# A change to a kernel

A Trainium2 kernel in Tile. Each change is traced through the code before it is run; then its result is given, and at the end why.

## The inputs

From the reference program:

~~~python
kernel_name = 'mk_xattn_seq_d4_seqx_r4_2b202d'
~~~

The reference program's inputs, by name, type and shape:

~~~text
x: float32 [4, 1024, 256]
ctx_1024: float32 [4, 77, 256]
fside_Bx16xSxS2_0: float32 [4, 16, 1024, 77]
mask_Bx16xSxS2_bk0: bool [4, 16, 1024, 77]
L0_xattn_w_qkv: float32 [256, 768]
L0_xattn_b_qkv: float32 [768]
L0_xattn_w_ckv: float32 [256, 512]
L0_xattn_b_ckv: float32 [512]
L0_xattn_g1: float32 [256]
L0_xattn_be1: float32 [256]
L0_xattn_g2: float32 [256]
L0_xattn_be2: float32 [256]
L0_xattn_gf: float32 [256]
L0_xattn_bf: float32 [256]
L0_xattn_w1: float32 [256, 1024]
L0_xattn_b1: float32 [1024]
L0_xattn_w2: float32 [1024, 256]
L0_xattn_b2: float32 [256]
L1_xattn_norm_w: float32 [256]
L1_xattn_Wq: float32 [256, 256]
L1_xattn_Wkv: float32 [256, 512]
L1_xattn_Wqf: float32 [16, 16]
L1_xattn_Wkf: float32 [16, 16]
L1_xattn_Wwin: float32 [256, 512]
L1_xattn_Wout: float32 [512, 256]
L2_xattn_Wq: float32 [256, 256]
L2_xattn_bq: float32 [256]
L2_xattn_Wk: float32 [256, 256]
L2_xattn_bk: float32 [256]
L2_xattn_Wv: float32 [256, 256]
L2_xattn_bv: float32 [256]
L2_xattn_Wo: float32 [256, 256]
L2_xattn_bo: float32 [256]
L2_xattn_gamma: float32 [256]
L2_xattn_beta: float32 [256]
L3_xattn_wq: float32 [256, 1024]
L3_xattn_wk: float32 [256, 1024]
L3_xattn_wv: float32 [256, 1024]
L3_xattn_wo: float32 [1024, 256]
L3_xattn_norm_w: float32 [256]
~~~

## The kernel

This version passes the check below. Parts that the changes do not touch are left out, as marked.

~~~python
from contextlib import ExitStack
import numpy as np
import concourse.bass as bass
import concourse.tile as tile
from concourse import mybir
from concourse.masks import make_identity
from concourse._compat import with_exitstack
F32 = mybir.dt.float32
U8 = mybir.dt.uint8
BF16 = mybir.dt.bfloat16
AF = mybir.ActivationFunctionType
ALU = mybir.AluOpType
AX = mybir.AxisListType
P = 128
NB, T, D, S = 4, 1024, 256, 77
H, DH, FF = 16, 16, 1024
NT = T // P
HP = 32
HH = H // 2
WIN = 64
HK = H * S
VW, VX = DH + 1, HP - DH - 1
NEG = -1.0e30
SC = 0.25
@with_exitstack
def tile_xattn_seq(ctx: ExitStack, tc: tile.TileContext, d: dict, out: bass.AP):
    nc = tc.nc
    cpool = ctx.enter_context(tc.tile_pool(name="const", bufs=1))
    wpool = ctx.enter_context(tc.tile_pool(name="weights", bufs=1))
    small = ctx.enter_context(tc.tile_pool(name="small", bufs=2))
    first = ExitStack()
    work = first.enter_context(tc.tile_pool(name="work", bufs=2))
    big = ctx.enter_context(tc.tile_pool(name="big", bufs=2, space=bass.MemoryType.PSUM))
    sm = ctx.enter_context(tc.tile_pool(name="sm", bufs=3, space=bass.MemoryType.PSUM))
# ... lines 35 to 54 left out
    def load_ctx(b):
        ct = small.tile([S, D], F32, name="ct", tag="sT")
        nc.sync.dma_start(out=ct, in_=d["ctx_1024"][b])
        pt = sm.tile([P, 2, S], F32, name="pt", tag="sm")
        for c in range(2):
            nc.tensor.transpose(pt[:, c, :], ct[:, c * P : (c + 1) * P], ident[:S, :S])
        nc.vector.tensor_copy(ctxT[:, b], pt)
    def load_plain(w_sb, w_dram):
        nc.sync.dma_start(out=w_sb, in_=w_dram.rearrange("(c p) n -> p c n", p=P))
    def load_padded(w_sb, w_dram):
        st = small.tile([P, 2, D], F32, name="st", tag="sT")
        load_plain(st, w_dram)
        nc.gpsimd.memset(w_sb, 0.0)
        nc.gpsimd.tensor_copy(
            w_sb.rearrange("p c (h r) -> p c h r", r=HP)[:, :, :, 0:DH],
            st.rearrange("p c (h r) -> p c h r", r=DH),
# ... lines 71 to 84 left out
    nc.gpsimd.memset(low, NEG)
# ... lines 86 to 88 left out
    nc.vector.tensor_reduce(
        onecol, ident.rearrange("p (j r) -> p j r", r=HP)[:, :, DH], axis=AX.X, op=ALU.add
# ... lines 91 to 109 left out
    qks = [work.tile([P, 2, T + S], F32, name=f"qk{i}", tag=f"qk{i}", bufs=1) for i in range(3)]
# ... lines 111 to 124 left out
    ctn = work.tile([S, NB - 1, D], F32, name="ctn", tag="hT", bufs=3)
    nc.sync.dma_start(out=ctn, in_=d["ctx_1024"][1:NB].rearrange("b s e -> s b e"))
# ... lines 127 to 129 left out
    for i, key in enumerate(("L2_Wv_t", "L2_Wk_t")):
# ... lines 131 to 139 left out
    for b in range(2, NB):
        load_x(b)
    load3("wq", work, "y", bufs=1)
    def other_contexts():
        for b in range(1, NB):
            pt = sm.tile([P, 2, S], F32, name="pt", tag="sm")
            for c in range(2):
                nc.tensor.transpose(pt[:, c, :], ctn[:, b - 1, c * P : c * P + P], ident[:S, :S])
            nc.vector.tensor_copy(ctxT[:, b], pt)
# ... lines 149 to 152 left out
        ffw[1] = wpool.tile([P, 2, FF], F32, name="w1", tag="s3")
        load_plain(ffw[1], d["L0_xattn_w1"])
    def load_w2():
        row_tile("b2", "r5", d["L0_xattn_b2"])
        ffw[2] = wpool.tile([P, 8, D], F32, name="w2", tag="s4")
        load_plain(ffw[2], d["L0_xattn_w2"])
    load_cols_of(
        ("L0_xattn_gf", 2), ("L0_xattn_bf", 2), ("L0_xattn_b1", 8), ("L1_xattn_norm_w", 2),
        ("L2_xattn_bq", 2), ("L3_xattn_norm_w", 2),
    )
# ... lines 163 to 169 stand in the diff
    mpart = [work.tile([P, 4, 4, 3], F32, name=f"mpart{i}", tag=f"mpart{i}", bufs=1) for i in range(2)]
    vas = [work.tile([P, NT, HH * VW + VX], F32, name=f"va{i}", tag=f"va{i}", bufs=1) for i in range(2)]
    vcs = [work.tile([S, H * VW + VX], F32, name=f"vc{i}", tag=f"vc{i}", bufs=1) for i in range(2)]
    def first_constants():
        clear(qks[0])
        for m in mpart:
            nc.gpsimd.memset(m, NEG)
        nc.gpsimd.tensor_copy(identb, ident)
        nc.gpsimd.memset(maskd, 0.0)
        nc.gpsimd.affine_select(
            out=maskd, in_=maskd, compare_op=ALU.is_ge, fill=NEG, base=0,
# ... lines 181 to 186 left out
    def head_masks():
        nc.gpsimd.memset(hsel, 1.0)
        nc.gpsimd.affine_select(
            out=hsel, in_=hsel, compare_op=ALU.is_ge, fill=0.0, base=0,
            pattern=[[-DH, HH]], channel_multiplier=1,
        )
        nc.gpsimd.affine_select(
            out=hsel, in_=hsel, compare_op=ALU.is_ge, fill=0.0, base=DH - 1,
            pattern=[[DH, HH]], channel_multiplier=-1,
        )
        nc.vector.tensor_reduce(
            hsel4, hsel.rearrange("p (g e) -> p e g", e=4), axis=AX.X, op=ALU.add
        )
    def later_constants():
        clear(qks[1])
        yield
        clear(qks[2])
        yield
        nc.gpsimd.memset(maskw, 0.0)
        nc.gpsimd.affine_select(
            out=maskw, in_=maskw, compare_op=ALU.is_ge, fill=NEG, base=WIN,
            pattern=[[0, 2], [-1, P + WIN]], channel_multiplier=1,
        )
        nc.gpsimd.affine_select(
# ... lines 211 to 218 stand in the diff
        v = v[..., 0:n]
        names = "p t (h r) -> p t h r" if len(v.shape) == 3 else "p (h r) -> p h r"
        return v.rearrange(names, r=VW)[..., 0:DH]
    def inv_std(rs, mv, eps, rms):
        if rms:
            nc.gpsimd.tensor_tensor(rs, mv[:, :, 0], mv[:, :, 0], ALU.mult)
            nc.gpsimd.tensor_tensor(rs, rs, mv[:, :, 1], ALU.add)
            nc.gpsimd.tensor_scalar_add(rs, rs, eps)
        else:
            nc.gpsimd.tensor_scalar_add(rs, mv[:, :, 1], eps)
        nc.gpsimd.tensor_tensor(rs, rs, nhalf, ALU.pow)
    def stats_job(res, src_of, eps, rms):
        st = small.tile([P, NT, 6], F32, name="st6", tag="st6")
        mv = small.tile([P, NT, 2], F32, name="mv", tag="mv", bufs=3)
        rs = small.tile([P, NT], F32, name="rs", tag="rs", bufs=3)
# ... lines 234 to 245 left out
    def normed(dst, src, mv, rs, t):
        if mv is None:
            nc.vector.tensor_scalar(dst, src, rs[:, t : t + 1], None, ALU.mult)
        else:
            nc.vector.tensor_scalar(
                dst, src, mv[:, t, 0:1], rs[:, t : t + 1], ALU.subtract, ALU.mult
            )
    def to_features(xT, src_of, mv, rs, g, be):
        for q in range(2):
            xn = []
            for t in range(4 * q, 4 * q + 4):
# ... lines 257 to 259 left out
                xt = small.tile([P, D], F32, name="xn", tag="xn", bufs=4)
# ... lines 261 to 264 left out
            for c in range(2):
                pt = sm.tile([P, 4, P], F32, name="ptx", tag="sm")
                for i in range(4):
                    nc.tensor.transpose(pt[:, i, :], xn[i][:, c * P : (c + 1) * P], ident)
                dst = xT[:, c, 512 * q : 512 * q + 512]
                src = pt.rearrange("p i n -> p (i n)")
                if g is None:
                    nc.vector.tensor_copy(dst, src)
                elif be is None:
                    nc.vector.tensor_scalar(dst, src, g[:, c : c + 1], None, ALU.mult)
                else:
                    nc.vector.tensor_scalar(
                        dst, src, g[:, c : c + 1], be[:, c : c + 1], ALU.mult, ALU.add
                    )
                yield None
    def project_eight(st, w, half, xT, bias, n):
        for q in range(T // n):
            pp = sm.tile([P, n], F32, name="pp", tag="sm")
            for c in range(2):
                mm(
                    pp, w[:, c, P * half : P * half + P], xT[:, c, n * q : n * q + n],
                    start=(c == 0), stop=(c == 1),
                )
            o = st[:, n * q : n * q + n]
            if bias is None:
                nc.scalar.copy(o, pp)
            else:
                nc.scalar.activation(o, pp, AF.Identity, bias=bias, scale=1.0)
            yield
    def spread(dst, st, g):
        for j in range(4):
            r = slice(64 * g + DH * j, 64 * g + DH * j + DH)
            nc.sync.dma_start(out=dst[HP * j : HP * j + DH], in_=st[r, :])
    def stage():
        return [
            work.tile([P, NT, P], F32, name="st8", tag="lw", bufs=4).rearrange("p t n -> p (t n)")
            for _ in range(2)
        ]
    def project_values(dst, xT, w, col0, brow):
        for q in range(4):
            pv = sm.tile([P, 2, P], F32, name="ppv", tag="sm")
            for i in range(2):
                t = 2 * q + i
                for c in range(2):
                    mm(
                        pv[:, i, :], xT[:, c, P * t : P * t + P], w[:, c, col0 : col0 + P],
# ... lines 311 to 313 left out
            i4 = pv.rearrange("p t (h r) -> p t h r", r=DH)
            if brow is None:
                nc.vector.tensor_copy(o, i4)
            else:
                bb = brow[:, col0 : col0 + P].rearrange("p (h r) -> p h r", r=DH)
                nc.vector.tensor_tensor(
                    o, i4, bb.unsqueeze(1).to_broadcast([P, 2, HH, DH]), ALU.add
# ... lines 321 to 335 left out
    def normalise(pv, dst_of, eps):
        n = pv.shape[1]
        rec = small.tile([P, n], F32, name="rec", tag="rec", bufs=4)
# ... lines 339 to 346 left out
    class Job:
        def __init__(self, gen, n, a=0.0, b=1.0, rest=False, us=0.0):
            self.gen, self.n, self.a, self.b, self.did, self.rest = gen, n, a, b, 0, rest
            self.us = us
        def late(self, share):
            want = self.n * min(1.0, max(0.0, (share - self.a) / (self.b - self.a)))
            return want - self.did
        def piece(self):
            self.did += 1
            return next(self.gen, StopIteration) is not StopIteration
        def run(self, share):
            while self.late(share) > 1e-6:
                if not self.piece():
                    break
        def end(self):
            self.run(1.0)
            if self.rest:
                for _ in self.gen:
                    pass
    def gap(share, jobs):
# ... lines 367 to 372 left out
        for j in jobs:
            if not j.us:
                j.run(share)
    def fill(share, jobs, until):
        while True:
            due = [(j.late(share) * j.us, -i) for i, j in enumerate(jobs) if j.us and j.did < j.n]
# ... lines 379 to 382 left out
            if late < 2.0 * j.us + 1.0 and put[0] + 0.5 * j.us > until:
# ... lines 384 to 391 left out
    def burst(parts):
        rows = [it.matmuls(p, ps) for it, p, ps in parts]
# ... lines 394 to 398 left out
        for it, p, ps in parts:
            it.take(p, ps)
    def pair_tile():
        return big.tile([P, 2, 512], F32, name="ps", tag="big")
    def step(items, jobs):
# ... lines 404 to 415 left out
        work = sum(j.n * j.us for j in jobs)
        if work:
            reads = [0.3 + n * (0.1 + c / 455.0) - f / 600.0 for *_, n, c, f in bursts]
            lo, hi = -3.0, 30.0
            for _ in range(40):
                more = (lo + hi) / 2
                if sum(max(0.0, r + more) for r in reads) > work:
# ... lines 423 to 428 left out
        total, at, left = sum(needs), 0.0, 0.0
# ... lines 430 to 445 left out
    def maxima_into(qT, q0, m):
# ... lines 447 to 450 left out
        nc.vector.tensor_tensor(qs, pm.rearrange("p i n -> p (i n)"), qs, ALU.add)
    def extra_of(m):
        return m.rearrange("p i (j r) -> p i j r", r=HP)[:, :, :, DH]
    def settle(pv, dst_of, eps, then=None):
        sT = small.tile([P, 512], F32, name="sT", tag="sT")
        nc.scalar.copy(sT, pv)
        def rest():
            pt = sm.tile([P, 4, 4, HP], F32, name="pt4", tag="sm")
            for i in range(4):
                nc.tensor.transpose(
                    pt[:, i].rearrange("p j r -> p (j r)"), sT[:, P * i : P * i + P], ident
                )
            rec = small.tile([P, 4, 4], F32, name="rec4", tag="rec4")
            if eps is None:
                nc.vector.reciprocal(rec, pt[:, :, :, DH])
            else:
# ... lines 467 to 473 stand in the diff
        defer(1, rest)
    sums_in = {}
    class Max0:
        def __init__(self, u, segs, last):
            self.u, self.segs, self.last, self.own = u, segs, last, None
            if isinstance(segs, int):
                self.own = segs
                self.segs = [
                    (t, 0, S + P * t, S + P * t + P) for t in range(4 * segs, 4 * segs + 4)
                ]
            self.cols = sum(k1 - k0 for _, _, k0, k1 in self.segs)
        def matmuls(self, p, ps):
            u = self.u
            heads = tuple(enumerate((2 * p, 2 * p + 1)))
            rounds, o = [], 0
            for t, _, k0, k1 in self.segs:
                qs = slice(P * t, P * t + P)
                rounds.append([
                    ((ps[:, i, o : o + k1 - k0], u["qT"][rows_of(j), qs],
                      u["kT"][rows_of(j), k0:k1]), dict(start=(o == 0), stop=True))
# ... lines 494 to 496 left out
            if self.own is not None:
                rounds.append([
                    ((ps[:, i], identb, maskd.rearrange("p k n -> p (k n)")),
                     dict(start=False, stop=True))
                    for i in range(2)
                ])
            return rounds
        def take(self, p, ps):
            o = 0
            if self.own is not None:
                nc.vector.tensor_reduce(
                    mpart[self.own][:, :, 2 * p : 2 * p + 2, 0].rearrange("p t j -> p j t"),
                    ps.rearrange("p j (t n) -> p j t n", n=P), axis=AX.X, op=ALU.max,
                )
            for t, ci, k0, k1 in self.segs if self.own is None else ():
                bl, i = divmod(t, 4)
                w = k1 - k0
                nc.vector.tensor_reduce(
                    mpart[bl][:, i, 2 * p : 2 * p + 2, ci], ps[:, :, o : o + w],
                    axis=AX.X, op=ALU.max,
                )
                o += w
            if self.last is not None and p:
                u, bl = self.u, self.last
                m = mrow[bl]
                nc.vector.tensor_reduce(
                    extra_of(m), mpart[bl], axis=AX.X, op=ALU.max, negate=True
                )
                def into():
                    maxima_into(u["qT"], 512 * bl, m)
                    u["maxed"].add(bl)
# ... lines 528 to 533 left out
    def maxima0(u):
        return [Max0(u, segs, {4: 0, 10: 1}.get(i)) for i, segs in enumerate(MAX0)]
    class Sum0:
        def __init__(self, u, bl, kts, last):
            self.u, self.bl, self.kts, self.last = u, bl, kts, last
# ... lines 539 to 547 left out
        def matmuls(self, p, ps):
            u, n, rounds = self.u, self.n, []
            assert self.bl in u["maxed"]
            for kt, a, q, w in self.places():
                k0 = 0 if kt < 0 else S + P * kt
                q += 512 * self.bl
                rounds.append([
                    ((ps[:n, i, a : a + w], u["kT"][rows_of(j), k0 : k0 + n],
                      u["qT"][rows_of(j), q : q + w]), {})
                    for i, j in enumerate((2 * p, 2 * p + 1))
                ])
            return rounds
        def take(self, p, ps):
            if self.pe is None:
                self.pe = work.tile([P, 4, 512], F32, name="pe", tag="pe")
            o, n, k = self.lo, self.n, len(self.kts)
            pp = self.pe[:, 2 * p : 2 * p + 2]
            nc.scalar.activation(pp[:n, :, o:512], ps[:n, :, o:512], AF.Exp, scale=SC)
# ... lines 566 to 571 left out
        def sums(self):
            u, bl, n = self.u, self.bl, self.n
            quad = u["quad"]
            if self.kts[0] < 0:
                sums_in[0] = pvp.tile([P, 512], F32, name="pv0", tag="pv")
            pv = sums_in[0]
            for kt, a, q, w in self.places():
                for j in range(4):
                    if kt < 0:
                        lv = u["vc"][:, VW * (4 * quad + j) :]
                    else:
                        lv = u["va"][:, kt, VW * (4 * (quad % 2) + j) :]
                    mm(
                        pv[rows_of(j), q : q + w], lv[:, 0:HP], self.pe[:n, j, a : a + w],
# ... lines 586 to 596 stand in the diff
            Sum0(u, bl, kts, kts == (4 * bl + 2,)) for bl in range(2)
            for kts in ((-1,), *((kt,) for kt in range(4 * bl + 1)), (4 * bl + 1, 4 * bl + 3), (4 * bl + 2,))
        ]
    shared = {}
    made = []
    def new_unit(b, quad):
        qk = qks[len(made) % 3]
        made.append(quad)
        nc.sync.dma_start(
            out=qk[DH::HP, 0, 0:T].rearrange("p (i n) -> p i n", n=P),
            in_=zrow.unsqueeze(1).to_broadcast([4, NT, P]),
        )
        return dict(b=b, quad=quad, qT=qk[:, 0, :], kT=qk[:, 1, :], maxed=set())
    def heads0(b, half, dst):
        def begin(quad):
            u = dst[0, b, quad] = new_unit(b, quad)
            u["va"], u["vc"] = vas[half], vcs[b % 2]
            spread(u["kT"][:, 0:S], shared["kc", b][:, half, :], quad % 2)
            return u["qT"], u["kT"][:, S:]
        sts = stage()
        to = begin(2 * half)
        xT = shared["xT0", b]
        for k in range(2):
            yield from project_eight(
                sts[k], wqk0[:, k], half, xT, bqk0[:, 2 * k + half : 2 * k + half + 1], D
            )
            spread(to[k][:, 0:T], sts[k], 0)
        to = begin(2 * half + 1)
        for k in range(2):
            spread(to[k][:, 0:T], sts[k], 1)
        yield
    def stats0(b):
        res = shared["st0", b] = []
        yield from stats_job(res, lambda t: xs[b][:, t, :], 1e-5, False)
    def features0(b):
        xT = shared["xT0", b] = work.tile([P, 2, T], F32, name="xT0", tag="xT")
        mv, rs = shared["st0", b]
        yield from to_features(
            xT, lambda t: xs[b][:, t, :], mv, rs, cols["L0_xattn_g1"], cols["L0_xattn_be1"]
        )
    def values0(b, half):
        yield from project_values(vas[half], shared["xT0", b], wv0, P * half, rows["bv0"])
    def context0(b):
# ... lines 640 to 646 left out
        kc = shared["kc", b] = work.tile([P, 2, S], F32, name="kc", tag="kc", bufs=1)
        nc.vector.tensor_tensor(
            kc, pk, bck0.unsqueeze(2).to_broadcast([P, 2, S]), ALU.add
# ... lines 650 to 653 left out
    def ffn_norms(b):
        x = xs[b]
        y = shared["y", b] = work.tile([P, NT, D], F32, name="y", tag="y", bufs=1)
        res = []
        yield from stats_job(res, lambda t: x[:, t, :], 1e-5, False)
        mv, rs = res
        for t in range(NT):
            normed(y[:, t, :], x[:, t, :], mv, rs, t)
            nc.gpsimd.tensor_tensor(y[:, t, :], y[:, t, :], rows["g2"], ALU.mult)
            nc.gpsimd.tensor_tensor(y[:, t, :], y[:, t, :], rows["be2"], ALU.add)
            yield
        res = shared["sty", b] = []
        yield from stats_job(res, lambda t: y[:, t, :], 1e-5, False)
    def ffn_features(b):
        y = shared["y", b]
        yT = shared["yT", b] = work.tile([P, 2, T], F32, name="yT", tag="xT")
        mv, rs = shared["sty", b]
        yield from to_features(
            yT, lambda t: y[:, t, :], mv, rs, cols["L0_xattn_gf"], cols["L0_xattn_bf"]
        )
    def ffn(b):
        x, yT = xs[b], shared["yT", b]
        hs = {}
        for q in range(5):
            for half in range(2):
                if q < 4:
                    h = hs[q, half] = work.tile([P, 4, D], F32, name="hT", tag="hT", bufs=3)
                    for f in range(4):
                        ph = sm.tile([P, D], F32, name="ph", tag="sm")
                        fs = slice(P * (4 * half + f), P * (4 * half + f + 1))
                        for c in range(2):
                            mm(
                                ph, ffw[1][:, c, fs], yT[:, c, D * q : D * q + D],
                                start=(c == 0), stop=(c == 1),
                            )
                        nc.vector.tensor_scalar(
                            h[:, f, :], ph,
                            cols["L0_xattn_b1"][:, 4 * half + f : 4 * half + f + 1], None, ALU.add,
                        )
                        if half and f == 3:
                            for k in range(2):
                                nc.scalar.activation(hs[q, k], hs[q, k], AF.Gelu)
                        yield
                if q and half == 0:
                    h2 = [hs.pop((q - 1, k)) for k in range(2)]
                    for i in range(2):
                        xq = x[:, 2 * q - 2 + i, :]
                        n = D if whole else P
                        for a in range(0, D, n):
                            po = sm.tile([P, n], F32, name="po", tag="sm")
                            for f in range(8):
                                mm(
                                    po, h2[f // 4][:, f % 4, P * i : P * i + P],
                                    ffw[2][:, f, a : a + n], start=(f == 0), stop=(f == 7),
                                )
                            nc.vector.tensor_tensor(xq[:, a : a + n], po, xq[:, a : a + n], ALU.add)
                            if a + n == D:
                                nc.gpsimd.tensor_tensor(xq, xq, rows["b2"], ALU.add)
                            for _ in range(n // 64):
                                yield
    NS = NB * S
# ... lines 715 to 718 left out
    HALF, DIAG = HH * S * P, S * P + DH
# ... lines 720 to 740 left out
    def values2():
# ... lines 742 to 748 left out
        for b in range(NB):
# ... lines 750 to 754 left out
            for e in range(2):
                to = kept_v[b, e].rearrange("(j x) -> j x", x=DIAG)[:, 0 : S * P]
# ... lines 757 to 773 left out
    def folded(dst, pairs, act):
        for heads, lhs, rhs in pairs:
            for at, lo in ((0, 0), (P, P), (NS - P, 2 * P)):
                hi = at + P
                us = place(2, 512).rearrange("p (e n) -> p e n", e=2)
# ... lines 779 to 781 left out
                for e in range(2):
                    evict(us[:, e, :], pu[e], act or e == 0)
                b = lo // S
                while lo < hi:
                    n = min(hi, S * b + S) - lo
                    nc.sync.dma_start(
                        out=dst[b, heads, lo - S * b : lo - S * b + n, :].rearrange("e s n -> s e n"),
                        in_=us[lo - at : lo - at + n],
# ... lines 790 to 792 left out
    def heads3(key):
        kv = shared[key] = [
            work.tile([P, 3, NS], F32, name="kv3", tag="hT", bufs=3) for _ in range(3)
# ... lines 796 to 799 left out
    def keys3():
        for f in range(8):
            for c in range(2):
                pg = [sm.tile([P, NS], F32, name="pg", tag="sm") for _ in range(2)]
                for e in range(2):
                    r = slice(64 * e, 64 * e + 64)
                    mm(
                        pg[e], l3["wq"][r, f, P * c : P * c + P], shared["wk"][f // 3][r, f % 3, :],
# ... lines 808 to 814 left out
    def folded3():
        two = [slice(0, 64), slice(64, P)]
        yield from folded(
# ... lines 818 to 825 left out
    l1 = {}
    def load_wout():
        l1["wout"] = wpool.tile([P, 4, D], F32, name="wout", tag="s7")
        load_plain(l1["wout"], d["L1_xattn_Wout"])
    def feature_weights():
        wf = small.tile([DH, 2, 4, HP], F32, name="wf", tag="sT")
        nc.gpsimd.memset(wf, 0.0)
        for i, key in enumerate(("L1_Wkf_t", "L1_Wqf_t")):
            for j in range(4):
                nc.sync.dma_start(out=wf[:, i, j, 0:DH], in_=d[key])
# ... lines 836 to 840 left out
        l1["wf"] = cpool.tile([P, P], F32, name="wfd")
        nc.gpsimd.memset(l1["wf"], 0.0)
        for j in range(4):
            nc.vector.tensor_copy(l1["wf"][rows_of(j), rows_of(j)], pf[rows_of(j), rows_of(j)])
        yield
    def load1():
        w = plain_pair("w1q")
        l1["wq"], l1["wwk"] = w[:, 0], w[:, 1]
        w = wpool.tile([P, 2048], F32, name="w1v", tag="s2")
        l1["wk"] = w[:, 0:1024].rearrange("p (c n) -> p c n", c=2)
        l1["wv"] = w[:, 1024:1536].rearrange("p (c n) -> p c n", c=2)
        l1["wwv"] = w[:, 1536:2048].rearrange("p (c n) -> p c n", c=2)
        load_padded(l1["wk"], d["L1_xattn_Wkv"][:, 0:256])
        load_plain(l1["wq"], d["L1_xattn_Wq"])
        load_plain(l1["wwk"], d["L1_xattn_Wwin"][:, 0:256])
        load_plain(l1["wv"], d["L1_xattn_Wkv"][:, 256:512])
        load_plain(l1["wwv"], d["L1_xattn_Wwin"][:, 256:512])
    class Max1:
        cols = 384
        def __init__(self, u, w):
            self.u, self.w = u, w
        def matmuls(self, p, ps):
            u, w = self.u, self.w
            rounds = []
            for i in range(2):
                t = 2 * w + i
                cuts = ((P * t - WIN, P * t + P, 0),) if t else ((0, WIN, 0), (0, P, WIN))
                for k0, k1, o in cuts:
                    rounds.append([
                        ((ps[:, e, 256 * i + o : 256 * i + o + k1 - k0],
                          u["qT"][rows_of(j), P * t : P * t + P], u["kT"][rows_of(j), k0:k1]),
# ... lines 872 to 892 stand in the diff
                    u["maxed"].add(bl)
                defer(1, into)
    def head_cols(u, key, bl):
        quad = u["quad"]
        return shared[key, u["b"], quad // 2][:, 4 * bl : 4 * bl + 4, 64 * (quad % 2) :][
            :, :, 0:64
        ].rearrange("p t (j r) -> p t j r", r=DH)
    class Lin1:
        cols = 512
        def __init__(self, u, bl):
            self.u, self.bl, self.pe = u, bl, None
        def matmuls(self, p, ps):
            u = self.u
            q = slice(512 * self.bl, 512 * self.bl + 512)
            return [[
                ((ps[:S, i, :], shared["kf", u["b"]][rows_of(j), u["quad"], :], u["qT"][rows_of(j), q]), {})
                for i, j in enumerate((2 * p, 2 * p + 1))
            ]]
        def take(self, p, ps):
            if self.pe is None:
                self.pe = work.tile([P, 4, 512], F32, name="pel", tag="pe")
            nc.scalar.activation(
                self.pe[:S, 2 * p : 2 * p + 2, :], ps[:S], AF.Square, bias=1.0, scale=0.5
# ... lines 916 to 925 left out
    class Win1:
# ... lines 927 to 929 left out
        def matmuls(self, p, ps):
            u, rounds = self.u, []
            assert {self.w // 2, min(1, (self.w + 1) // 2)} <= u["maxed"]
            for i in range(2):
                k0 = P * (2 * self.w + i)
                rounds.append([
                    ((ps[:, e, 256 * i : 256 * i + P + WIN], u["kT"][rows_of(j), k0 : k0 + P],
                      u["qT"][rows_of(j), k0 : k0 + P + WIN]), {})
                    for e, j in enumerate((2 * p, 2 * p + 1))
                ])
            return rounds
        def take(self, p, ps):
            if self.pe is None:
                self.pe = work.tile([P, 4, 2, 256], F32, name="pew", tag="pe")
            pp = self.pe[:, 2 * p : 2 * p + 2]
            nc.scalar.activation(
                pp[:, :, :, 0 : P + WIN],
                ps.rearrange("p j (i n) -> p j i n", i=2)[:, :, :, 0 : P + WIN], AF.Exp, scale=SC,
# ... lines 948 to 953 left out
            nc.gpsimd.affine_select(
                out=pf[:, :, WIN : P + WIN], in_=pf[:, :, WIN : P + WIN],
# ... lines 956 to 958 left out
        def sums(self):
# ... lines 960 to 964 left out
            def add(kt, o, cut, first):
# ... lines 966 to 972 left out
            for i in range(2):
                o = P * ((2 * w + i) % 4)
                add(2 * w + i, o, slice(0, min(P + WIN, 512 - o)), o == 0)
            if w == 1:
                keep = u["edge"] = work.tile([P, 4, WIN], F32, name="edge", tag="edge")
                nc.gpsimd.tensor_copy(keep, self.pe[:, :, 1, P : P + WIN])
            if w == 2:
                for j in range(4):
                    mm(
                        pv[rows_of(j), 0:WIN],
# ... lines 983 to 987 left out
    def weights1(u):
        if (u["b"], u["quad"]) == (NB - 1, 2):
            w = wpool.tile([P, 2048], F32, name="lw3", tag="s1")
            w = w.rearrange("p (k t n) -> p k t n", k=2, n=P)
            shared["lin", NB - 1, 1], shared["win", NB - 1, 1] = w[:, 0], w[:, 1]
        elif u["quad"] % 2 == 0:
            for key in ("lin", "win"):
                shared[key, u["b"], u["quad"] // 2] = work.tile(
                    [P, NT, P], F32, name=key, tag="lw", bufs=4
                )
        return [Lin1(u, 0), Win1(u, 0), Win1(u, 1), Lin1(u, 1), Win1(u, 2), Win1(u, 3)]
    def heads1(b, half, dst):
        def begin(quad):
            u = dst[1, b, quad] = new_unit(b, quad)
            u["va"], u["vc"] = vas[half], vcs[b % 2]
            return u["qT"], u["kT"]
        if b == 0:
            sts = shared["st8", 0, half]
        else:
# ... lines 1007 to 1017 stand in the diff
        yield
    def stats1(b):
        res = shared["st1", b] = []
        yield from stats_job(res, lambda t: xs[b][:, t, :], 1e-6, True)
    def features1(b):
        xT = shared["xT1", b] = work.tile([P, 2, T], F32, name="xT1", tag="xT")
        rs = shared["st1", b][1]
        yield from to_features(
            xT, lambda t: xs[b][:, t, :], None, rs, cols["L1_xattn_norm_w"], None
        )
    def values1(b, half):
        yield from project_values(vas[half], shared["xT1", b], l1["wwv"], P * half, None)
    def context1(b):
        pk = sm.tile([P, 4, S], F32, name="pk1", tag="sm")
        for g in range(4):
            for c in range(2):
                mm(
                    pk[:, g, :], l1["wk"][:, c, P * g : P * g + P], ctxT[:, b, c, :],
                    start=(c == 0), stop=(c == 1),
                )
        kx = work.tile([P, 4, S], F32, name="kx", tag="kx", bufs=1)
        nc.vector.tensor_copy(kx, pk)
        yield
        context_values(b, l1["wv"], None)
        yield
        pk = sm.tile([P, 4, S], F32, name="pkf", tag="sm")
        mm(pk.rearrange("p g s -> p (g s)"), l1["wf"], kx.rearrange("p g s -> p (g s)"))
        kf = work.tile([P, 4, S], F32, name="kf", tag="kf")
        nc.vector.tensor_copy(kf, pk)
        shared["kf", b] = kf
        yield
    def combine1(b, half):
        x = xs[b]
        lin, win = shared["lin", b, half], shared["win", b, half]
        for q in range(4):
            pt = sm.tile([P, 4, P], F32, name="ptc", tag="sm")
            for i in range(2):
                for k, src in enumerate((lin, win)):
                    nc.tensor.transpose(pt[:, 2 * i + k, :], src[:, 2 * q + i, :], ident)
            ct = small.tile([P, 4, P], F32, name="cT", tag="sT")
            nc.scalar.copy(ct, pt)
            yield
            yield
            po = sm.tile([P, 2, D], F32, name="po1", tag="sm")
            for i in range(2):
                for k in range(2):
                    mm(
                        po[:, i, :], ct[:, 2 * i + k, :], l1["wout"][:, 2 * k + half, :],
                        start=(k == 0), stop=(k == 1),
                    )
            xq = x[:, 2 * q : 2 * q + 2, :]
            nc.vector.tensor_tensor(xq, po, xq, ALU.add)
            yield
# ... lines 1071 to 1074 left out
    def turned(s, group, pT):
        n = min(4, NC - 4 * group)
        ps = sm.tile([P, 4, P], F32, name="psT", tag="sm")
        for k in range(n):
            c = 4 * group + k
            nc.tensor.transpose(ps[:, k, :], s[:, P * c : P * c + P], ident)
        nc.scalar.copy(pT[:, 4 * group : 4 * group + n, :], ps[:, 0:n, :])
    def new_scores():
        s = late.tile([P, P * NC], F32, name="s", tag="s", bufs=4)
        nc.gpsimd.memset(s[:, HK:], 0.0)
        return s
    def load2():
        w = wpool.tile([P, 2, 2, D], F32, name="w2q", tag="s3")
        for i, key in enumerate(("L2_Wq_t", "L2_Wo_t")):
# ... lines 1089 to 1121 left out
    def prep2(b):
        x = xs[b]
        xT = late.tile([P, 2, T], F32, name="xT2", tag="xT")
# ... lines 1125 to 1148 left out
    def slot2(i, tiles, at, gap2):
# ... lines 1150 to 1163 left out
        if a:
            for o in range(2):
                ps = pair_tile()
# ... lines 1167 to 1237 left out
    def features3(b):
        xT = shared["xT3", b] = late.tile([P, 2, T], F32, name="xT3", tag="xT")
# ... lines 1240 to 1251 left out
    def slot3(i, tiles, at, gap2):
        a, p2 = None, tiles.get(i - 2)
        if i < NB * NT:
            b, t = divmod(i, NT)
            a = tiles[i] = dict(b=b, t=t)
            G, _ = shared["b3", b]
            xT = shared["xT3", b]
# ... lines 1259 to 1262 left out
        for o in range(2):
            if p2:
                turned(p2["s"], o, pT)
            if a:
                ps = pair_tile()
                for e in range(2):
                    k0 = (2 * o + e) * 4 * S
                    for c in range(2):
                        mm(
                            ps[:, e, 0 : 4 * S], xT[:, c, P * t : P * t + P],
                            G[:, c, k0 : k0 + 4 * S], start=(c == 0), stop=(c == 1),
                        )
                pv = ps[:, :, 0 : 4 * S].rearrange("p i (h s) -> p i h s", s=S)
                mo = m[:, HH * o : HH * o + HH].rearrange("p (i h) -> p i h", i=2)
                nc.vector.tensor_reduce(mo, pv, axis=AX.X, op=ALU.max)
                nc.vector.tensor_tensor(
                    s[:, HH * S * o : HH * S * (o + 1)].rearrange("p (i h s) -> p i h s", i=2, s=S),
                    pv, mo.unsqueeze(3).to_broadcast([P, 2, 4, S]), ALU.subtract,
# ... lines 1281 to 1284 left out
        if a:
            nc.scalar.activation(s[:, 0:HK], s[:, 0:HK], AF.Exp)
            s3 = s[:, 0:HK].rearrange("p (h k) -> p h k", k=S)
            den = small.tile([P, H], F32, name="den", tag="den")
            nc.vector.tensor_reduce(den, s3, axis=AX.X, op=ALU.add)
            nc.vector.reciprocal(den, den)
            nc.gpsimd.tensor_tensor(
                s3, s3, den.unsqueeze(2).to_broadcast([P, H, S]), ALU.mult
            )
        if p2:
# ... lines 1295 to 1300 left out
            nc.vector.tensor_tensor(xt, po, xt, ALU.add)
# ... lines 1302 to 1308 left out
    units = {}
    live = {}
    def keep(key, gen):
        if key not in live:
            live[key] = gen()
        return live[key]
    def jobs0(b, quad):
        j = []
        if quad % 2 == 0:
            a = 0.4 if (b, quad) == (0, 0) else 0.0
            j.append(Job(keep(("h0", b, quad // 2), None), 1, a, a + 0.01, True))
        if (b, quad) in ((0, 0), (0, 2), (1, 0)):
            more_places()
        if b == 0 and quad == 0:
            j.append(Job(later_constants(), 3, 0.0, 0.4))
            j.append(Job(keep("c00", None), 1, 0.1, 0.2, us=0.85))
            j.append(Job(values0(0, 0), 4, 0.2, 0.8, us=0.85))
            j.append(Job(other_contexts(), 3, 0.0, 0.1))
            j.append(Job(feature_weights(), 3, 0.5, 1.0))
            j.append(Job(values2(), 5, 0.3, 0.9, us=0.85))
            j.append(Job(keys2(), 4, 0.5, 0.9, us=0.5))
        if (b, quad) == (0, 1):
            j.append(Job(heads3("wk"), 8, 0.0, 1.0, us=1.03))
        if (b, quad) == (0, 2):
            j.append(Job(keys3(), 16, 0.0, 1.0, us=1.03))
        if (b, quad) == (0, 3):
            j.append(Job(heads3("wv"), 8, 0.0, 1.0, us=1.03))
        if (b, quad) in ((1, 0), (1, 1)):
            j.append(Job(keep("f3", folded3), 15 - 6 * quad, 0.0, 1.0, quad == 1, us=0.85))
        if quad == 0 and b + 1 < NB:
            j.append(Job(stats0(b + 1), 8, 0.3 if b == 0 else 0.0, 1.0))
        if quad == 1:
            j.append(Job(values0(b, 1), 4, 0.15, 0.95, us=0.85))
            j.append(Job(keep(("h0", b, 1), lambda: heads0(b, 1, units)), 8, 0.0, 0.85, us=0.85))
            if b:
                j.append(Job(ffn_norms(b - 1), 24, 0.2, 1.0))
        if quad == 2:
            if b:
                j.append(Job(ffn_features(b - 1), 8, 0.0, 0.35))
            if b + 1 < NB:
                j.append(Job(features0(b + 1), 8, 0.62, 1.0))
            else:
                j.append(Job(stats1(0), 8, 0.0, 0.5))
                j.append(Job(features1(0), 8, 0.62, 1.0))
        if quad == 3:
            if b + 1 < NB:
                j.append(Job(values0(b + 1, 0), 4, 0.15, 0.9, us=0.85))
                j.append(Job(context0(b + 1), 2, 0.0, 0.4, us=0.9))
                j.append(Job(keep(("h0", b + 1, 0), lambda: heads0(b + 1, 0, units)), 8, 0.15, 0.85, us=0.85))
            else:
                j.append(Job(context1(0), 3, 0.3, 0.5))
                j.append(Job(values1(0, 0), 4, 0.4, 0.95, us=0.85))
                j.append(Job(keep(("h1", 0, 0), lambda: heads1(0, 0, units)), 4, 0.45, 0.85, us=1.7))
        for fb, n, a, last in (
            (b - 1, 15, 0.4, 0) if quad == 2 else (b - 1, 11, 0.0, 0) if quad == 3 else
            (b - 2, 24, 0.0, 0) if quad == 0 else (b - 2, 14, 0.0, 1),
        ):
            if fb >= 0:
                j.append(Job(keep(("ffn", fb), lambda: ffn(fb)), n, a, 0.97, last, us=0.85))
        return j
# ... lines 1369 to 1401 stand in the diff
        for t in ts:
            out.append((ms.pop(0) if ms and not isinstance(t, Lin1) else None, t))
        return out + [(m, None) for m in ms]
    run(stats0(0))
    first_constants()
    head_masks()
    next(keep("c00", lambda: context0(0)))
    run(features0(0))
    run4 = keep(("h0", 0, 0), lambda: heads0(0, 0, units))
    for _ in range(8):
        next(run4)
    prev = []
    for b in range(NB):
        for quad in range(4):
# ... lines 1416 to 1427 left out
            u = units[0, b, quad]
            step(pair_up(maxima0(u), prev), jobs0(b, quad))
            prev = weights0(u)
    shared["st8", 0, 1] = stage()
    whole.append(True)
    for b in range(NB):
        for quad in range(4):
            u = units[1, b, quad]
            step(pair_up([Max1(u, w) for w in range(4)], prev), jobs1(b, quad))
            prev = weights1(u)
            if (b, quad) == (1, 1):
# ... lines 1439 to 1445 stand in the diff
    late = ctx.enter_context(tc.tile_pool(name="late", bufs=2))
    kb = shared["k2"] = late.tile([P, 2, 4, NB, S], F32, name="kb", tag="kb", bufs=1)
    nc.sync.dma_start(out=kb.rearrange("p o h b s -> p o h (b s)"), in_=kept_k)
    load_sides(0)
    run(loads2(0))
    run(prep2(0))
    def slots(slot, lag, jobs_of, ending=None):
        tiles = {}
        for i0 in range(0, NB * NT, NT):
            jobs = jobs_of(i0 // NT)
# ... lines 1456 to 1464 left out
        def rest():
            for i in range(NB * NT, NB * NT + lag):
# ... lines 1467 to 1469 left out
    def jobs2(b):
        j = []
        if b == 0:
            j.append(Job(combine1(NB - 1, 1), 12, 0.0, 0.45, True))
        if b + 1 < NB:
            j.append(Job(loads2(b + 1), 1, 0.4, 0.41))
            j.append(Job(prep2(b + 1), 12, 0.1, 0.95, True))
        if 0 < b < NB:
            j.append(Job(norm2(b - 1), 16, 0.45, 1.0))
        if b == NB - 1:
# ... lines 1480 to 1483 left out
    def jobs3(b):
        j = []
        if b == 0:
            j.append(Job(norm2(NB - 1), 16, 0.15, 1.0))
        if b + 1 < NB:
# ... lines 1489 to 1493 left out
def kernel(**inputs):
    import concourse.bacc as bacc
    from concourse.bass_utils import run_bass_kernel_spmd
# ... lines 1497 to 1499 left out
    a["fside_t"] = fside.transpose(0, 2, 1, 3).reshape(NB, T, HK)
    a["mask_t"] = mask.transpose(0, 2, 1, 3).reshape(NB, T, HK)
    for k in ("Wkf", "Wqf"):
        a[f"L1_{k}_t"] = a.pop(f"L1_xattn_{k}").T
    for k in ("Wq", "Wk", "Wv", "Wo"):
        a[f"L2_{k}_t"] = a.pop(f"L2_xattn_{k}").T
    a["L3_wq"] = a.pop("L3_xattn_wq").T
# ... lines 1507 to 1514 left out
    out = nc.dram_tensor("out", (NB, T, D), F32, kind="ExternalOutput").ap()
# ... lines 1516 to 1519 left out
~~~

## The check

Each version is built for the chip and then run in the instruction-level simulator with its race detector on. The run must end, and the outputs must be finite and agree with the reference within bounds. A version can fail by a data race, a semaphore race, a deadlock, NaN or inf, wrong values, a read of memory that it has not written, or a refusal by the build. The simulator fills memory that was never written with NaN and refuses most reads of bytes that still belong to an earlier tile. Tile gives a tile its slot at its first write; tiles of one tag take their slots in the order in which the code first writes them, while other ready work may be reordered; a deadlock over slots is found when the kernel is built.

## Change 1, to the kernel above

~~~diff
--- before.py
+++ after.py
@@ -163,7 +163,6 @@
     identb = cpool.tile([P, P], BF16, name="identb")
     maskd = work.tile([P, 4, P], BF16, name="maskd", tag="maskd", bufs=1)
     maskw = work.tile([P, 2, P + WIN], BF16, name="maskw", tag="maskw", bufs=1)
-    maskw2 = work.tile([P, 2, P + WIN], BF16, name="maskw2", tag="maskw2", bufs=1)
     hsel = work.tile([P, HH], F32, name="hsel", tag="hsel", bufs=1)
     hsel4 = work.tile([P, 4], F32, name="hsel4", tag="hsel4", bufs=1)
     mrow = [work.tile([P, 4, P], F32, name=f"mrow{i}", tag=f"mrow{i}", bufs=1) for i in range(2)]
@@ -211,8 +210,7 @@
             out=maskw, in_=maskw, compare_op=ALU.is_ge, fill=NEG, base=0,
             pattern=[[0, 2], [1, P + WIN]], channel_multiplier=-1,
         )
-        nc.gpsimd.tensor_copy(maskw2, maskw)
-        nc.gpsimd.memset(maskw2[:, 0, 0:WIN], NEG)
+        nc.gpsimd.memset(maskw[:, 0, 0:WIN], NEG)
         yield
     def heads_of(v):
         n = v.shape[-1] // VW * VW
@@ -467,7 +465,7 @@
                 nc.vector.tensor_scalar(rec, pt[:, :, :, DH], eps, None, ALU.add)
                 nc.vector.reciprocal(rec, rec)
             nc.vector.tensor_tensor(
-                dst_of, pt[:, :, :, 0:DH], rec.unsqueeze(3).to_broadcast([P, 4, 4, DH]), ALU.mult
+                dst_of() if callable(dst_of) else dst_of, pt[:, :, :, 0:DH], rec.unsqueeze(3).to_broadcast([P, 4, 4, DH]), ALU.mult
             )
             if then:
                 then()
@@ -586,11 +584,15 @@
                         start=(kt < 0), stop=self.last, skip_group_check=True,
                     )
             if self.last:
-                ao = small.tile([P, 4, 4, DH], F32, name="ao", tag="ao")
+                got = []
+                def ao():
+                    t = small.tile([P, 768], F32, name="ao", tag="ao", bufs=1)
+                    got.append(t[:, 0 : 16 * DH])
+                    return got[0].rearrange("p (t j r) -> p t j r", t=4, r=DH)
                 x = xs[u["b"]]
                 xh = x[:, 4 * bl : 4 * bl + 4, 64 * quad : 64 * quad + 64]
                 def add():
-                    nc.gpsimd.tensor_tensor(xh, xh, ao.rearrange("p t j r -> p t (j r)"), ALU.add)
+                    nc.gpsimd.tensor_tensor(xh, xh, got[0].rearrange("p (t n) -> p t n", t=4), ALU.add)
                 settle(pv, ao, None, add)
     def weights0(u):
         return [
@@ -872,21 +874,20 @@
                          dict(start=not rounds, stop=True))
                         for e, j in enumerate((2 * p, 2 * p + 1))
                     ])
-            rounds.append([
-                ((ps[:, e].rearrange("p (i n) -> p i n", i=2)[:, :, 0 : P + WIN], identb,
-                  maskw if w else maskw2), dict(start=False, stop=True))
-                for e in range(2)
-            ])
             return rounds
         def take(self, p, ps):
             u, w = self.u, self.w
             bl, o = divmod(2 * w, 4)
             m = mrow[bl]
             mo = extra_of(m)[:, o : o + 2, 2 * p : 2 * p + 2].rearrange("p i j -> p j i")
-            nc.vector.tensor_reduce(
-                mo, ps.rearrange("p j (i n) -> p j i n", i=2)[:, :, :, 0 : P + WIN],
-                axis=AX.X, op=ALU.max, negate=True,
+            n = P + WIN
+            v = small.tile([P, 4 * n], F32, name="ms", tag="ao", bufs=1)
+            v = v.rearrange("p (j i n) -> p j i n", j=2, n=n)
+            nc.vector.tensor_tensor(
+                v, ps.rearrange("p j (i n) -> p j i n", i=2)[:, :, :, 0:n],
+                (maskw[:, 1:2] if w else maskw).unsqueeze(1).to_broadcast([P, 2, 2, n]), ALU.add,
             )
+            nc.vector.tensor_reduce(mo, v, axis=AX.X, op=ALU.max, negate=True)
             if w % 2 and p:
                 def into():
                     maxima_into(u["qT"], 512 * bl, m)
@@ -1007,11 +1008,12 @@
             y = work.tile([P, NT, D], F32, name="st8", tag="y", bufs=1)
             y = y.rearrange("p t n -> p (t n)")
             sts = [y[:, T * k : T * k + T] for k in range(2)]
+        xT = shared["xT1", b]
+        yield from project_eight(sts[0], l1["wq"], half, xT, None, 512)
         to = begin(2 * half)
-        xT = shared["xT1", b]
-        for k, w in enumerate((l1["wq"], l1["wwk"])):
-            yield from project_eight(sts[k], w, half, xT, None, 512)
-            spread(to[k][:, 0:T], sts[k], 0)
+        spread(to[0][:, 0:T], sts[0], 0)
+        yield from project_eight(sts[1], l1["wwk"], half, xT, None, 512)
+        spread(to[1][:, 0:T], sts[1], 0)
         to = begin(2 * half + 1)
         for k in range(2):
             spread(to[k][:, 0:T], sts[k], 1)
@@ -1369,33 +1371,38 @@
     def jobs1(b, quad):
         j = []
         h = 4 * b + quad
-        if h == 0:
-            j.append(Job(keep(("ffn", 2), None), 24, 0.0, 1.0))
+        if h <= 1:
+            j.append(Job(keep(("ffn", 2), None), (22, 16)[h], 0.0, 1.0, h == 1, us=0.85))
         if h == 1:
-            j.append(Job(keep(("ffn", 2), None), 14, 0.0, 1.0, True))
             j.append(Job(ffn_norms(3), 24, 0.2, 1.0))
         if h == 2:
-            j.append(Job(ffn_features(3), 8, 0.0, 0.5))
+            j.append(Job(ffn_features(3), 8, 0.0, 0.3))
         if 2 <= h <= 5:
-            j.append(Job(keep(("ffn", 3), lambda: ffn(3)), (14, 11, 25, 14)[h - 2],
-                         0.6 if h == 2 else 0.0, 1.0, h == 5))
+            j.append(Job(keep(("ffn", 3), lambda: ffn(3)), (17, 12, 17, 18)[h - 2],
+                         0.35 if h == 2 else 0.0, 1.0, h == 5, us=0.85))
         if quad % 2 == 0:
             j.append(Job(keep(("h1", b, quad // 2), None), 1, 0.0, 0.01, True))
+        if quad < 2:
+            j.append(Job(keep(("h1", b, 1), lambda: heads1(b, 1, units)), 2,
+                         0.0 if quad else 0.2, 0.75 if quad else 0.95, us=1.7))
         if quad == 1:
-            j.append(Job(keep(("h1", b, 1), lambda: heads1(b, 1, units)), 4, 0.0, 0.75))
-            j.append(Job(values1(b, 1), 4, 0.25, 0.95))
-        if quad == 2 and b + 1 < NB:
-            j.append(Job(stats1(b + 1), 8, 0.0, 0.6))
-            j.append(Job(features1(b + 1), 8, 0.65, 1.0))
-        if quad == 3 and b + 1 < NB:
-            j.append(Job(context1(b + 1), 3, 0.0, 0.3))
-            j.append(Job(values1(b + 1, 0), 4, 0.25, 0.9))
-            j.append(Job(keep(("h1", b + 1, 0), lambda: heads1(b + 1, 0, units)), 4, 0.1, 0.75))
-        cb, half, a, last = (
-            (b - 1, 0, 0.0, 1), (b - 1, 1, 0.4, 0), (b - 1, 1, 0.0, 1), (b, 0, 0.4, 0)
+            j.append(Job(values1(b, 1), 4, 0.15, 0.95, us=0.85))
+        if b + 1 < NB:
+            if quad == 1:
+                j.append(Job(stats1(b + 1), 8, 0.0, 0.8))
+            if quad == 2:
+                j.append(Job(features1(b + 1), 8, *((0.35, 0.65) if h == 2 else (0.0, 0.5))))
+            if quad == 3:
+                j.append(Job(context1(b + 1), 3, 0.0, 0.3, us=0.85))
+                j.append(Job(values1(b + 1, 0), 4, 0.2, 0.95, us=0.85))
+            if quad > 1:
+                j.append(Job(keep(("h1", b + 1, 0), lambda: heads1(b + 1, 0, units)), 2,
+                             0.0 if quad == 3 else 0.7 if h == 2 else 0.55, 0.75 if quad == 3 else 1.0, us=1.7))
+        cb, half, n, a, last = (
+            (b - 1, 0, 8, 0.0, 1), (b - 1, 1, 4, 0.4, 0), (b - 1, 1, 8, 0.0, 1), (b, 0, 4, 0.4, 0)
         )[quad]
         if cb >= 0:
-            j.append(Job(keep(("comb", cb, half), lambda: combine1(cb, half)), 6, a, 1.0, last))
+            j.append(Job(keep(("comb", cb, half), lambda: combine1(cb, half)), n, a, 1.0, last, us=0.75))
         return j
     def pair_up(ms, ts):
         out, ms = [], list(ms)
@@ -1439,7 +1446,7 @@
                 load2()
     step(
         pair_up([], prev),
-        [Job(keep(("comb", 3, 0), None), 6, 0.0, 1.0, True)],
+        [Job(keep(("comb", 3, 0), None), 8, 0.0, 1.0, True)],
     )
     flush()
     first.close()
~~~

### Trace

1. The hunks in order.
 - The `maskw2` tile (768 B per partition, pool `work`) goes.
 - `later_constants` now writes `NEG` into `maskw[:, 0, 0:WIN]`.
 - `settle` accepts a callable `dst_of`.
 - `Sum0.sums` creates `ao` lazily as `[P, 768]`, tag "ao", `bufs=1`, pool `small`.
 - `Max1.matmuls` loses its mask round. `take` adds the mask on VectorE into `ms` (tag "ao") and reduces that.
 - `heads1` runs its first projection before `begin(2 * half)`.
 - `jobs1` has new counts, shares and `us`, moves `stats1` to quad 1, and spreads `heads1` over two steps. The last combine job takes 8 pieces.

2. Mask contents. `maskw` is zeroed, then kept where `WIN + p - n >= 0` and `n - p >= 0`, so both slots hold the band p <= n <= p+64. Slot 0 then loses n < 64. Window w=0 uses the whole tile: tile t=0 takes slot 0 and t=1 takes slot 1. Windows 1 to 3 use `maskw[:, 1:2]`, the plain band, for both tiles. These are the values the two old masks gave. The writes sit in the third piece of a job with n=3 in step (0,0) of the first phase, so they precede every `Max1`. No printed line names `maskw2` any more.

3. PSUM without the mask round. Each `ps[:, e]` is 512 fp32, one bank.
 - w=0: t=0 writes columns 0:64 with `start=True`, then 64:192 with start false. t=1 has k0=64, k1=256 and writes 256:448.
 - w=2: t=4 writes 0:192 and t=5 writes 256:448.
 
 Does a start-false product add onto stale data? The Trainium skill's PSUM page says the first start clears the whole bank's bits on the quadrants written, here all four, so later columns overwrite. The read covers 0:192 and 256:448 of each bank, all written. The mask round did not supply any of those first writes.

4. Operands of the new add. `ps` gives `[P,2,2,192]` with steps 512, 256, 1. The mask is `[P,1,2,192]` or `[P,1,1,192]` broadcast to the same shape. The output is contiguous, 4·192 = 768. There is one PSUM input and one SBUF input, within the rule of at most one tensor input from PSUM. The result is fp32 in SBUF, so the narrow PSUM-write rule does not apply. Three free dimensions also occur in `slot3`'s subtract from `pv`. Mixed fp32 and bf16 inputs suit an engine that computes in fp32. The reduce keeps its axis, negate and `[P,2,2]` output.

5. The "ao" slot. Could one buffer deadlock? `ms` is written and read by adjacent VectorE calls. `ao()` runs only inside `rest`, in the argument of the multiply that writes it, and `then()` at once traces the GpSimd add that reads it. No other "ao" tile is created between. Its reader depends on nothing later, so the next first write only waits. `got` is local to each `sums` call; 256 columns split as (4,4,16) and as (4,64), matching `xh`. `Lin1` and `Win1` pass slices, which take the other arm. The net growth is 1024 - 768 = 256 B while `work` lives and 1024 B later; the full total cannot be formed from the printed lines.

6. `heads1` pieces. With n=512 each projection yields twice.
 - Pieces 1 and 2: the first projection.
 - Piece 3: `begin(2*half)`, the spread to `to[0]`, half of the second projection.
 - Piece 4: its other half.
 - Piece 5: the spread to `to[1]`, and the next unit.
 
 Quad 0 and quad 1 run two pieces each of `("h1", b, 1)`, quad 2 the fifth. Likewise quads 2, 3 and the next quad 0 for `("h1", b+1, 0)`. So `begin` falls in the step before `units[1, b, quad]` is read. Three `qks` rotate: at quad 3, unit 4 takes unit 1's buffer, and unit 1's weights ran in step 2.

7. Staging. For b >= 1 the staging is tag "y", one buffer.
 - h=2: `ffn_features(3)` reads y over shares 0 to 0.3; `heads1(1,0)` first writes staging after 0.7.
 - h=4: its piece 5 is due at share 0 to 0.01; `heads1(1,1)` starts at 0.2.
 - h=6: the piece at 0.01 precedes the start at 0.55.
 
 For b=0, "lw" has four slots. The first staging tile is now written at h=0 and the second at h=1, with `lin` and `win` from h=1. `heads1(0,0)`'s pair is read out at the start of h=0, leaving exactly four. At h=3 the next `lin` needs a slot, and the staging was last read at h=2's start.

8. Is xT1(b+1) complete when the early projection reads it? `Job.run` rounds upwards, so at h=2 the eighth feature piece is due once the share passes 0.35 + 0.3·7/8 = 0.6125, and heads start at 0.7. Elsewhere it is due past 0.4375, and heads start at 0.55. The body of `fill` that decides early placement is left out, so the shares are taken as printed. Slots of "xT" number two: at h=2 yT(2) and xT1(0) are finished, so yT(3) and xT1(1) fit. yT(3) ends at h=5, and xT1(2) comes at h=6.

9. The move of `stats1`. At h=1 it reads `xs[1]`, whose ffn ended in phase 0; at h=5, `xs[2]`, ended at h=1; at h=9, `xs[3]`, ended at h=5. At h=1 it overlaps `ffn_norms(3)`: three `mv` and three `rs` tiles against `bufs=3`. For "st6", two slots serve three tiles. The second norms statistics start past 0.2 + 0.8·16/24 = 0.733, when the first norms tile has been consumed. If a step of share starts that tile before `stats1` has ended, it can still take the slot of the first norms tile, so the remaining statistics still proceed.

10. Counts.
 - `ffn` yields 32 for hidden pieces and 32 for outputs: 64. ffn(2): 15+11+22+16 = 64. ffn(3): 17+12+17+18 = 64.
 - `combine1` yields 12 = 4+8, including the last one at 8 after 4. Starts stay at 0.4, after the settles of the previous step.
 - `values1` moves from 0.25 to 0.15 and 0.2; the old readers of `vas` belong to weights finished in the preceding step, and trailing sums are ordered by the tracer. The exact deferral distance is left out.

11. "sT" under the combine job: `ct` is held over two yields while `settle` needs the other slot. The `settle` tiles are read out by their own `rest`, so the other slot likely frees while `ct` is held, and waiting resolves.

12. Weighing. No certain fault appears. The riskiest new access is the early projection's read of xT1, closed by the features ending at 0.65 or 0.5 before heads at 0.7 or 0.55. The remaining doubts are unseen placement in `fill` and the extra 256 B and 1 KiB. The forecast is a pass.

Verdict before the run: it passes the check (chance of passing: 81 in 100).

### Result

The version passed the check. It also gave the right result on a Trainium2 chip.

## Why change 1 passed

A near version deadlocked:

~~~text
DeadlockException: Deadlock detected!
Tile xn_9328 (needed by I-9329, InstTensorScalarPtr from kernel.py::246) is waiting for a slot of tag 'xn' (without tag= or offset=, a tile's tag is its name) of pool 'small' (bufs=4); all of that tag's slots are held by xn_9306, xn_9308, xn_9310, xn_9312.
If the tiles on a line above must be live at the same time, raise bufs= for their tag or give some of them another tag.
  line 1520, in kernel: with tile.TileContext(nc) as tc:
~~~

From that version to this one:

~~~diff
--- before.py
+++ after.py
@@ -466,5 +466,5 @@
                 nc.vector.reciprocal(rec, rec)
             nc.vector.tensor_tensor(
-                dst_of, pt[:, :, :, 0:DH], rec.unsqueeze(3).to_broadcast([P, 4, 4, DH]), ALU.mult
+                dst_of() if callable(dst_of) else dst_of, pt[:, :, :, 0:DH], rec.unsqueeze(3).to_broadcast([P, 4, 4, DH]), ALU.mult
             )
             if then:
@@ -585,10 +585,13 @@
                     )
             if self.last:
-                ao = small.tile([P, 768], F32, name="ao", tag="ao", bufs=1)
-                ao = ao[:, 0 : 16 * DH].rearrange("p (t j r) -> p t j r", t=4, r=DH)
+                got = []
+                def ao():
+                    t = small.tile([P, 768], F32, name="ao", tag="ao", bufs=1)
+                    got.append(t[:, 0 : 16 * DH])
+                    return got[0].rearrange("p (t j r) -> p t j r", t=4, r=DH)
                 x = xs[u["b"]]
                 xh = x[:, 4 * bl : 4 * bl + 4, 64 * quad : 64 * quad + 64]
                 def add():
-                    nc.gpsimd.tensor_tensor(xh, xh, ao.rearrange("p t j r -> p t (j r)"), ALU.add)
+                    nc.gpsimd.tensor_tensor(xh, xh, got[0].rearrange("p (t n) -> p t n", t=4), ALU.add)
                 settle(pv, ao, None, add)
     def weights0(u):
@@ -1389,5 +1392,5 @@
                 j.append(Job(stats1(b + 1), 8, 0.0, 0.8))
             if quad == 2:
-                j.append(Job(features1(b + 1), 8, 0.0, 0.5))
+                j.append(Job(features1(b + 1), 8, *((0.35, 0.65) if h == 2 else (0.0, 0.5))))
             if quad == 3:
                 j.append(Job(context1(b + 1), 3, 0.0, 0.3, us=0.85))
@@ -1395,5 +1398,5 @@
             if quad > 1:
                 j.append(Job(keep(("h1", b + 1, 0), lambda: heads1(b + 1, 0, units)), 2,
-                             0.0 if quad == 3 else 0.55, 0.75 if quad == 3 else 1.0, us=1.7))
+                             0.0 if quad == 3 else 0.7 if h == 2 else 0.55, 0.75 if quad == 3 else 1.0, us=1.7))
         cb, half, n, a, last = (
             (b - 1, 0, 8, 0.0, 1), (b - 1, 1, 4, 0.4, 0), (b - 1, 1, 8, 0.0, 1), (b, 0, 4, 0.4, 0)
~~~

The change could most easily have broken at step h == 2, where two `to_features` generators share tag "xn", whose `bufs=4` holds exactly one quartet. A quartet is freed only after the c == 1 transposes, and a `yield None` separates c == 0 from c == 1.

In the near version `ffn_features(3)` ran over shares 0.0 to 0.3 and `features1(1)` over 0.0 to 0.5, so their pieces alternated. The message shows the result: xn_9328 waits while four earlier tiles, xn_9306 to xn_9312, hold all four slots. The quoted kernel.py::246, allowing for the two lines removed above it, falls on the `normed` arm without `mv`. That arm serves `features1`, so the waiting tile is its own. The message names only the holding tiles, not their job: they may be one `ffn_features(3)` quartet or parts of both jobs' quartets. How the circle closes is not printed in full. Each job counts 8 pieces but only four yields per generator are printed, so the left-out lines 257 to 259 and 261 to 264 may yield inside a quartet and let each job hold part of one; or the freeing transposes, written later, may queue for "sm" tiles behind the waiting job's.

The line that keeps this version right is `(0.35, 0.65) if h == 2`. The eighth `ffn_features` piece is due past 0.2625, and that job comes first in the list, so its quartets are finished before `features1` starts. Starting heads at 0.7 keeps the projection behind the moved features. The rule is slot supply and write order, taken from the code and the message.

The trace in hindsight. The forecast was right, but its reasons miss the place that mattered. Step 8 compared `features1` with its reader and counted "xT" slots. Tag "xn" appears in no step, so step 12's "riskiest new access is the early projection's read of xT1" ranks a secondary risk first. The decisive fact is that 0.35 lies above 0.3, keeping the two feature jobs apart.

The recounts hold: ffn 15+11+22+16 and 17+12+17+18 both give 64, combine gives 12, and the shares 0.6125 and 0.733 are right.

Steps 8 and 10 rested partly on left-out lines (`fill`, deferral), step 9 on the unseen body of `stats_job`, and step 11 on a guess. The pass settles those doubts and the space doubt for this version.

To carry over. When job shares are moved, check every pair of generators that may now alternate for a shared tag whose `bufs` covers only one generator's tiles held across a yield. Here, two `to_features` jobs on "xn" must not overlap.
